# A change to a kernel

A Trainium2 kernel in raw Bass. Each change is traced through the code before it is run; then its result is given, and at the end why.

## The inputs

The reference program's inputs, by name, type and shape:

~~~text
x: float32 [50000, 256]
src: int32 [50000]
dst: int32 [50000]
edge_type_2: int32 [50000]
L0_gnn_W_rel: float32 [2, 256, 256]
L0_gnn_b_rel: float32 [2, 256]
L0_gnn_W_ih: float32 [1024, 256]
L0_gnn_b_ih: float32 [1024]
L0_gnn_b_hh: float32 [1024]
L0_gnn_W1: float32 [128, 256]
L0_gnn_b1: float32 [128]
L0_gnn_W2: float32 [128, 128]
L0_gnn_b2: float32 [128]
L0_gnn_W3: float32 [256, 128]
L0_gnn_b3: float32 [256]
~~~

## The kernel

This version passes the check below. Parts that the changes do not touch are left out, as marked.

~~~python
import concourse.bass as bass
from concourse import mybir
from contextlib import ExitStack
F32 = mybir.dt.float32
F16 = mybir.dt.float16
I32 = mybir.dt.int32
ALU = mybir.AluOpType
ACT = mybir.ActivationFunctionType
P = 128
D = 256
KH = D // P
NODES = 50000
# ... lines 13 to 15 left out
BLOCKS = 4
ROWS = 125
COLS = EDGES // BLOCKS // ROWS
PAIR = 2 * P
BLOCK_PAIRS = (ROWS * COLS + 2 * (PAIR - 1)) // PAIR
BLOCK_TILES = 2 * BLOCK_PAIRS
BLOCK_SLOTS = BLOCK_PAIRS * PAIR
PAIRS = BLOCKS * BLOCK_PAIRS
TILES = 2 * PAIRS
# ... lines 25 to 27 left out
PARTS = 3
SRC_LOW, DST_LOW = 5, 10
DST_HIGH = NODES.bit_length() - DST_LOW
# ... lines 31 to 36 stand in the diff
AGG_PART = AGG_ROWS // P * D
# ... lines 38 to 44 stand in the diff
CHUNKS = 6
WEIGHT_LOADS = 14
CHUNK_ROWS = [0, 512, 768, 128, 640, 896]
# ... lines 48 to 59 stand in the diff
    def slot(self, ring):
        assert self.unroll % ring == 0
        return self.u % ring
    def turn(self, ring):
        return self.j * (self.unroll // ring) + self.u // ring
# ... lines 65 to 70 stand in the diff
    def within(self, count):
        return not isinstance(self.j, int) or 0 <= self.n < count
# ... lines 73 to 86 stand in the diff
        ctx.enter_context(nc.allow_non_contiguous_dma(reason="bias columns, once"))
        def sb(name, shape, dt=F32):
            return ctx.enter_context(nc.sbuf_tensor(name, shape, dt))
        def sem(name):
            return ctx.enter_context(nc.semaphore(name))
        bank = [ctx.enter_context(nc.psum_tensor(f"bank{i}", [P, 512], F32)) for i in range(8)]
        agg = nc.dram_tensor("agg", (AGG_ROWS, D), F32).ap()
        dst_rows = nc.dram_tensor("dst_rows", (TILES, P), F32).ap()
        iotaf = sb("iotaf", [P, P])
        part_id = sb("part_id", [P, 1])
        ident = sb("ident", [P, P])
        ones = sb("ones", [P, P])
        ones16 = sb("ones16", [P, PAIR], F16)
        earlier = sb("earlier", [P, SAME_BLOCKS, P], F16)
# ... lines 101 to 103 left out
        src_slot = sb("src_slot", [P, TILES], I32)
        dst_slot = sb("dst_slot", [P, TILES])
        pair_rel = sb("pair_rel", [1, PAIRS], I32)
        REL_W = KH * 2 * D
        relT = sb("relT", [P, NUM_REL * REL_W], F16)
        relT_v = relT[:, :].rearrange("p (r k s o) -> p r k s o", r=NUM_REL, k=KH, s=2)
        ihT = sb("ihT", [P, KH, 2, CHUNKS * P], F16)
        w1T = sb("w1T", [P, 2, KH * RH], F16)
        w2T = sb("w2T", [P, 2, RH], F16)
        w3T = sb("w3T", [P, 2, D], F16)
        brel_parts = sb("brel_parts", [P, NUM_REL * D], F16)
# ... lines 115 to 129 left out
        s_hi = sb("s_hi", [P, 2, KH * PAIR], F16)
        s_lo = sb("s_lo", [P, 2, KH * PAIR], F16)
        h_hi = sb("h_hi", [P, 2, KH * PAIR], F16)
        h_lo = sb("h_lo", [P, 2, KH * PAIR], F16)
        m_hi = sb("m_hi", [P, 4, 2 * D], F16)
        m_lo = sb("m_lo", [P, 4, 2 * D], F16)
        same = sb("same", [P, 2, SAME_BLOCKS, P], F16)
        same_before = sb("same_before", [P, 2, SAME_BLOCKS, P], F16)
        count_tmp = sb("count_tmp", [P, 2, SAME_BLOCKS, P], F16)
        before = sb("before", [P, 4, 2])
# ... lines 140 to 143 left out
        def tmp(name, shape, dt=F32):
            return prep_ctx.enter_context(nc.sbuf_tensor(name, shape, dt))
        upper = tmp("upper", [P, P])
        zeros = tmp("zeros", [P, ZERO_W])
        edge_i = tmp("edge_i", [ROWS, 3, BLOCKS, COLS], I32)
        rel_f = tmp("rel_f", [ROWS, BLOCKS, COLS])
        is_rel = tmp("is_rel", [ROWS, 2, BLOCKS, COLS])
        cum = tmp("cum", [ROWS, 2, BLOCKS, COLS])
        row_total = tmp("row_total", [ROWS, 2 * BLOCKS])
        prefix = tmp("prefix", [P, 4 * BLOCKS])
        slot_a = tmp("slot_a", [ROWS, BLOCKS, COLS])
        slot_b = tmp("slot_b", [ROWS, BLOCKS, COLS])
        slot_i = tmp("slot_i", [ROWS, BLOCKS, COLS], I32)
        tile_i = tmp("tile_i", [ROWS, BLOCKS, COLS], I32)
        tile16 = tmp("tile16", [ROWS, BLOCKS * COLS], F16)
        lane16 = tmp("lane16", [ROWS, BLOCKS * COLS], F16)
        parts_i = tmp("parts_i", [ROWS, PARTS, BLOCKS * COLS], I32)
        mixed_i = tmp("mixed_i", [ROWS, 2, BLOCKS * COLS], I32)
        dst_1 = tmp("dst_1", [ROWS, BLOCKS * COLS], I32)
# ... lines 163 to 171 stand in the diff
        dst_plus = tmp("dst_plus", [P, BLOCKS * BLOCK_TILES])
        dst_mark = tmp("dst_mark", [P, BLOCKS * BLOCK_TILES])
        dst_row_sb = tmp("dst_row_sb", [BLOCK_TILES, BLOCKS, P])
        rel_nat = tmp("rel_nat", [P, NUM_REL, KH, D])
        ih_nat = tmp("ih_nat", [P, CHUNKS, D])
        w1_nat = tmp("w1_nat", [P, D])
        w2_nat = tmp("w2_nat", [P, RH])
        w3_nat = tmp("w3_nat", [P, KH, RH])
        brel_row = tmp("brel_row", [2, NUM_REL * D])
        brel_hi = tmp("brel_hi", [2, NUM_REL * D], F16)
        prep_ctx.close()
        agg_in = sb("agg_in", [P, 2, UT, D])
        a_hi = sb("a_hi", [P, 2, KH, UNIT], F16)
        a_lo = sb("a_lo", [P, 2, KH, UNIT], F16)
# ... lines 186 to 191 left out
        hn_hi = sb("hn_hi", [P, 2, KH, UNIT], F16)
        hn_lo = sb("hn_lo", [P, 2, KH, UNIT], F16)
        x1 = sb("x1", [P, UNIT])
        x1_hi = sb("x1_hi", [P, UNIT], F16)
        x1_lo = sb("x1_lo", [P, UNIT], F16)
        x2 = sb("x2", [P, UNIT])
        x2_hi = sb("x2_hi", [P, UNIT], F16)
        x2_lo = sb("x2_lo", [P, UNIT], F16)
        y = sb("y", [P, 2, UT, D])
        edges_in = sem("edges_in")
        weights_in = sem("weights_in")
        consts = sem("consts")
        zero_tile = sem("zero_tile")
        agg_zeroed = sem("agg_zeroed")
        prep = sem("prep")
        totals_ready = sem("totals_ready")
        prefix_ready = sem("prefix_ready")
        prefix_read = sem("prefix_read")
        hot_is_ready = sem("hot_is_ready")
        iota_ready = sem("iota_ready")
        hot_ready = sem("hot_ready")
        hot_last_ready = sem("hot_last_ready")
        hot_used = sem("hot_used")
        block_placed = sem("block_placed")
        block_out = sem("block_out")
        pair_rel_ready = sem("pair_rel_ready")
        src_slots_ready = sem("src_slots_ready")
        dst_slots_ready = sem("dst_slots_ready")
# ... lines 220 to 225 stand in the diff
        w_lo = sem("w_lo")
        bias_ready = sem("bias_ready")
        src_loaded = [sem(f"src_loaded{i}") for i in range(8)]
# ... lines 229 to 240 left out
        s_hi_ready = sem("s_hi_ready")
        s_ready = sem("s_ready")
# ... lines 243 to 278 left out
        def weight_groups():
# ... lines 280 to 284 left out
            for k in range(KH):
                for part in range(2):
                    cs = range(part * CHUNKS // 2, (part + 1) * CHUNKS // 2)
                    cols = slice(part * half, (part + 1) * half)
# ... lines 289 to 294 left out
            return groups
        GROUPS = weight_groups()
        W_BANK = [bank[4 + g % 4] for g in range(len(GROUPS))]
# ... lines 298 to 309 stand in the diff
            return t[bass.ds(unit_rows(u), UNIT), :].rearrange("(p t) d -> p t d", t=UT)
        block = ctx.enter_context(nc.Block())
        @block.sync
        def _(sp):
            for i, t in enumerate((src, dst, rel)):
                sp.dma_start(edge_i[:, i, :, :], t.rearrange("(b p c) -> p b c", b=BLOCKS, c=COLS)).then_inc(edges_in, 16)
            for r in range(NUM_REL):
                sp.dma_start(rel_nat[:, r, :, :], w_rel[r, :, :].rearrange("(c p) i -> p c i", p=P)).then_inc(weights_in, 16)
            for c in range(CHUNKS // KH):
                row = CHUNK_ROWS[c]
                sp.dma_start(ih_nat[:, c::CHUNKS // KH, :],
                             w_ih[row:row + D, :].rearrange("(h p) i -> p h i", p=P)).then_inc(weights_in, 16)
            sp.dma_start(w1_nat[:, :], w1).then_inc(weights_in, 16)
            sp.dma_start(w2_nat[:, :], w2).then_inc(weights_in, 16)
            sp.dma_start(w3_nat[:, :, :], w3.rearrange("(c p) i -> p c i", p=P)).then_inc(weights_in, 16)
            sp.wait_ge(zero_tile, 1)
            sp.wait_ge(edges_in, 48)
# ... lines 327 to 347 stand in the diff
                    wait_from(sp, same_ready, (g.n - 1) * 2)
# ... lines 349 to 354 stand in the diff
                k = at + 2
                if k.within(UNITS):
                    wait_from(sp, a_turned, k.n - 1)
                    sp.dma_start(agg_in[:, k.slot(2), :, :], unit_view(agg, k.n)).then_inc(agg_loaded[k.slot(2)], 16)
                k = at - 3
                if k.within(UNITS):
                    sp.wait_ge(x_added[k.slot(2)], 16 * (k.turn(2) + 1))
                    if isinstance(k.n, int) and k.n == UNITS - 1:
                        sp.wait_ge(stored[(k - 1).slot(2)], 16 * ((k - 1).turn(2) + 1))
                    sp.dma_start(unit_view(out, k.n), y[:, k.slot(2), :, :]).then_inc(stored[k.slot(2)], 16)
            run_steps(sp, -2, last=UNITS + 3, step=node_step, **NODE_RUN)
            for s in range(2):
                sp.wait_ge(stored[s], 16 * len(range(s, UNITS, 2)))
        @block.gpsimd
        def _(pool):
# ... lines 370 to 380 left out
            def step(at):
                if not at.odd:
                    return
                k = at - 4
                if k.within(PAIRS):
                    g = k.quad
                    pool.wait_ge(idx_ready, k.n + 1)
                    if isinstance(k.n, int) and g.n == 0:
                        pool.wait_ge(agg_zeroed, 16 * ZERO_DMAS)
                    pool.wait_ge(summed_ready, (g.n + 1) * 2)
                    wait_from(pool, scattered, g.n * 16 * QUAD)
                    pool.sem_inc(scatters_cleared, 1)
                    for t in range(QUAD):
                        e = k - 1 + t // 2
                        nc.gpsimd.indirect_dma_start(
                            out=agg[:, :],
                            out_offset=bass.IndirectOffsetOnAxis(ap=scatter_idx[:, e.slot(8), t % 2:t % 2 + 1], axis=0),
                            in_=summed[:, g.slot(4), t, :], in_offset=None, compute_op=ALU.add).then_inc(scattered, 16)
                for k in (at + 7, at + 8):
                    if k.within(PAIRS):
                        pool.wait_ge(src_loaded[k.slot(8)], 16 * (k.turn(8) + 1))
                        wait_from(pool, normed, k.n - 7)
                        pool.sem_inc(gathers_cleared, 1)
                        for t in range(2):
                            nc.gpsimd.indirect_dma_start(
                                out=xg[:, k.slot(8), t, :], out_offset=None, in_=x[:, :],
                                in_offset=bass.IndirectOffsetOnAxis(ap=src_ring[:, k.slot(8), t:t + 1], axis=0)
                            ).then_inc(gathered[k.slot(8)], 16)
            run_steps(pool, -8, last=PAIRS + 5, step=step, **EDGE_RUN)
            def node_step(at):
                k = at - 2
                if k.within(UNITS):
                    pool.wait_ge(y_ready, k.n + 1)
                    nc.gpsimd.dma_start(out=y[:, k.slot(2), :, :], in_=unit_view(x, k.n),
                                        accum_op=ALU.add).then_inc(x_added[k.slot(2)], 16)
            run_steps(pool, 2, last=UNITS + 2, step=node_step, **NODE_RUN)
        @block.scalar
        def _(act):
# ... lines 419 to 425 left out
            nc.scalar.copy(iota16[:, :, :], iotaf[0:ROWS, :].unsqueeze(2).to_broadcast([ROWS, P, BATCH])).then_inc(iota_ready, 1)
            for g, (_, targets) in enumerate(GROUPS):
                act.wait_ge(w_turned, g + 1)
                for lo, hi, to_hi, _, k in targets:
                    last = nc.scalar.copy(to_hi, part_view(W_BANK[g], lo, hi, k))
# ... lines 431 to 450 stand in the diff
                    g = k.quad
                    act.wait_ge(sum_done, g.n + 1)
                    wait_from(act, scattered, (g.n - 3) * 16 * QUAD)
                    for half in range(2):
                        nc.scalar.copy(summed[:, g.slot(4), half * 2:half * 2 + 2, :].rearrange("p t d -> p (t d)"),
                                       B_G[half][:, :]).then_inc(summed_ready, 1)
# ... lines 457 to 463 stand in the diff
                    for t in range(2):
                        blocks = same_span(2 * k.odd + t)
                        last = nc.scalar.activation(count_tmp[:, k.quad.slot(2), blocks, :],
                                                    same_before[:, k.quad.slot(2), blocks, :], ACT.Copy,
                                                    accum_out=before[:, k.slot(4), t:t + 1])
                    last.then_inc(before_ready, 1)
                k = at + 2
                if k.within(PAIRS):
                    act.wait_ge(var_ready, k.n + 1)
                    nc.scalar.activation(std[:, k.slot(2), :], mean_var[:, k.slot(4), :, 1], ACT.Sqrt,
                                         bias=eps[:, 0:1]).then_inc(std_ready, 1)
                k = at - 1
                if k.within(PAIRS):
                    act.wait_ge(h_done, k.n + 1)
                    nc.scalar.activation(h_hi[:, k.slot(2), :], B_H[k.slot(2)][:, :], ACT.Relu).then_inc(h_hi_ready, 1)
                k = at + 1
                if k.within(PAIRS):
                    act.wait_ge(shift_ready, k.n + 1)
                    for t in range(2):
# ... lines 483 to 488 stand in the diff
                    nc.scalar.activation(m_hi[:, k.slot(4), :], B_M[k.slot(2)][:, :], ACT.Relu).then_inc(m_hi_ready, 1)
            run_steps(act, -2, last=PAIRS + 5, step=step, **EDGE_RUN)
            def gate(k, c):
# ... lines 492 to 500 left out
            def node_step(at):
                if at.within(UNITS):
# ... lines 503 to 506 left out
                if k.within(UNITS):
                    act.wait_ge(x1_done, k.n + 1)
                    nc.scalar.activation(x1[:, :], N_X[:, :], ACT.Relu, bias=b1_col[:, 0:1]).then_inc(x1_f_ready, 1)
                if at.within(UNITS):
                    gate(at, 3)
                k = at + 1
                if k.within(UNITS):
# ... lines 514 to 516 left out
                if at.within(UNITS):
                    gate(at, 4)
                k = at - 1
                if k.within(UNITS):
                    act.wait_ge(x2_done, k.n + 1)
                    nc.scalar.activation(x2[:, :], N_X[:, :], ACT.Relu, bias=b2_col[:, 0:1]).then_inc(x2_f_ready, 1)
# ... lines 523 to 527 left out
        def _(dve):
            done = [0]
            def chained(ins):
                done[0] += 1
                ins.then_inc(prep, 1)
                dve.wait_ge(prep, done[0])
            nc.vector.memset(zeros[:, :], 0.0).then_inc(zero_tile, 1)
# ... lines 535 to 562 left out
            nc.vector.tensor_copy(prefix[:, :], bank[0][:, 0:4 * BLOCKS]).then_inc(prefix_read, 1)
            dve.wait_ge(prefix_read, 1)
            nc.vector.tensor_tensor(pair_rel[:, :].rearrange("p (b q) -> p b q", b=BLOCKS), pair_start[:, :, :],
                                    prefix[0:1, 2 * BLOCKS:3 * BLOCKS].unsqueeze(2).to_broadcast([1, BLOCKS, BLOCK_PAIRS]),
                                    ALU.is_ge).then_inc(pair_rel_ready, 1)
            for b in range(BLOCKS):
                nc.vector.tensor_scalar(slot_a[:, b, :], cum[:, 0, b, :], prefix[0:ROWS, b:b + 1],
                                        -1.0 - BLOCK_SLOTS, ALU.add, ALU.add)
                last = nc.vector.tensor_scalar(slot_b[:, b, :], cum[:, 1, b, :], prefix[0:ROWS, BLOCKS + b:BLOCKS + b + 1],
                                               -1.0, ALU.add, ALU.mult)
            chained(last)
            nc.vector.tensor_tensor(slot_a[:, :, :], slot_a[:, :, :], is_rel[:, 0, :, :], ALU.mult)
            chained(nc.vector.tensor_tensor(slot_b[:, :, :], slot_b[:, :, :], is_rel[:, 1, :, :], ALU.mult))
            chained(nc.vector.scalar_tensor_tensor(out=slot_i[:, :, :].rearrange("p b c -> p (b c)"),
                                                   in0=slot_a[:, :, :].rearrange("p b c -> p (b c)"),
                                                   scalar=float(BLOCK_SLOTS),
                                                   in1=slot_b[:, :, :].rearrange("p b c -> p (b c)"),
                                                   op0=ALU.add, op1=ALU.add))
            chained(nc.vector.tensor_scalar(tile_i[:, :, :], slot_i[:, :, :], 7, None, ALU.arith_shift_right))
            chained(nc.vector.tensor_copy(tile16[:, :], tile_i[:, :, :].rearrange("p b c -> p (b c)")))
            chained(nc.vector.tensor_scalar(tile_i[:, :, :], slot_i[:, :, :], P - 1, None, ALU.bitwise_and))
            nc.vector.tensor_copy(parts16[:, :, :], parts_i[:, 0:PARTS - 1, :])
            nc.vector.tensor_copy(last_part[:, :], parts_i[:, PARTS - 1, :])
            chained(nc.vector.tensor_copy(lane16[:, :], tile_i[:, :, :].rearrange("p b c -> p (b c)")))
            for g, (_, targets) in enumerate(GROUPS):
                dve.wait_ge(w_hi, g + 1)
                for lo, hi, to_hi, to_lo, k in targets:
                    last = nc.vector.tensor_tensor(to_lo, part_view(W_BANK[g], lo, hi, k), to_hi, ALU.subtract)
                last.then_inc(w_lo, 1)
            dve.wait_ge(weights_in, 16 * WEIGHT_LOADS)
            nc.vector.tensor_tensor(gate_b[:, :], bih_col[:, :], bhh_col[:, :], ALU.add)
            chained(nc.vector.tensor_copy(brel_hi[:, :], brel_row[:, :]))
            chained(nc.vector.tensor_tensor(brel_parts[0:2, :], brel_row[:, :], brel_hi[:, :], ALU.subtract))
# ... lines 596 to 644 stand in the diff
                    dve.wait_ge(stats_ready, k.n + 1)
                k = at - 3
                if k.within(PAIRS):
                    dve.wait_ge(m_hi_ready, k.n + 1)
                    nc.vector.scalar_tensor_tensor(out=m_lo[:, k.slot(4), :], in0=B_M[k.slot(2)][:, :], scalar=0.0,
# ... lines 650 to 652 left out
                if k.within(PAIRS):
                    for t in range(2):
                        last = nc.vector.bn_aggr(mean_var[:, k.slot(4), t, :], stats[:, k.slot(2), t, :])
                    last.then_inc(var_ready, 1)
# ... lines 657 to 663 stand in the diff
                if k.within(PAIRS):
                    g = k.quad
                    dve.wait_ge(dst_loaded[g.slot(2)], 16 * (g.turn(2) + 1))
                    if not at.within(PAIRS):
                        wait_from(dve, sum_done, g.n - 1)
                    for t in range(2):
                        blocks = same_span(2 * k.odd + t)
                        last = nc.vector.tensor_scalar(same[:, g.slot(2), blocks, :].rearrange("p a b -> p (a b)"),
                                                       dst_ring[:, g.slot(2), 0:(2 * k.odd + t + 1) * P],
                                                       dst_slot[:, bass.ds(k.n * 2 + t, 1)], None, ALU.is_equal)
                    last.then_inc(same_ready, 1)
                k = at - 1
                if k.within(PAIRS):
                    dve.wait_ge(h_hi_ready, k.n + 1)
                    nc.vector.scalar_tensor_tensor(out=h_lo[:, k.slot(2), :], in0=B_H[k.slot(2)][:, :], scalar=0.0,
# ... lines 679 to 681 left out
                if k.within(PAIRS):
# ... lines 683 to 685 left out
                if k.within(PAIRS):
                    dve.wait_ge(before_ready, k.n + 1)
                    nc.vector.scalar_tensor_tensor(out=idx_f[:, k.slot(4), :], in0=before[:, k.slot(4), :], scalar=SPARE,
                                                   in1=dst_slot[:, bass.ds(k.n * 2, 2)], op0=ALU.mult,
                                                   op1=ALU.add).then_inc(idx_f_ready, 1)
                k = at + 2
                if k.within(PAIRS):
                    dve.wait_ge(rstd_ready, k.n + 1)
                    nc.vector.scalar_tensor_tensor(out=shift[:, k.slot(2), :], in0=mean_var[:, k.slot(4), :, 0], scalar=-1.0,
                                                   in1=rstd[:, k.slot(2), :], op0=ALU.mult,
                                                   op1=ALU.mult).then_inc(shift_ready, 1)
                k = at + 3
                if k.within(PAIRS):
# ... lines 699 to 703 left out
                if k.within(PAIRS):
                    dve.wait_ge(same_ready, k.n + 1)
                    blocks = slice(same_span(2 * k.odd).start, same_span(2 * k.odd + 1).stop)
                    nc.vector.tensor_tensor(same_before[:, k.quad.slot(2), blocks, :].rearrange("p a b -> p (a b)"),
# ... lines 708 to 713 stand in the diff
                    if not k.odd:
                        wait_from(dve, scattered, (k.quad.n - 3) * 16 * QUAD)
                    nc.vector.tensor_tensor(scatter_idx[:, k.slot(8), :], idx_f[:, k.slot(4), :], spare_row[:, 2 * k.odd:2 * k.odd + 2],
                                            ALU.min).then_inc(idx_ready, 1)
            run_steps(dve, -3, last=PAIRS + 4, step=step, **EDGE_RUN)
            def cell_of(k, half):
                dve.wait_ge(gate_ready, k.n * CHUNKS + half * 3 + 2)
                nc.vector.tensor_tensor(cell[:, half, :], g_i[:, half, :], g_g[:, half, :], ALU.mult).then_inc(cell_ready, 1)
            def hidden(k, half):
                dve.wait_ge(tcell_ready, k.n * KH + half + 1)
                nc.vector.tensor_tensor(hn[:, half, :], g_o[:, half, :], tcell[:, half, :], ALU.mult).then_inc(hn_f_ready, 1)
# ... lines 725 to 731 left out
            def result(k, part):
                rows = slice(part * UT // 2, (part + 1) * UT // 2)
# ... lines 734 to 736 left out
                ins = nc.vector.tensor_tensor(y[:, k.slot(2), rows, :],
                                              N_Y[part][:, :].rearrange("p (t d) -> p t d", t=UT // 2),
                                              b3_all[:, :].unsqueeze(1).to_broadcast([P, UT // 2, D]), ALU.add)
                if part == 1:
                    ins.then_inc(y_ready, 1)
            def node_step(at):
# ... lines 743 to 762 left out
                if k.within(UNITS):
                    for h in range(KH):
                        dve.wait_ge(a_hi_ready, k.n * KH + h + 1)
                        last = nc.vector.scalar_tensor_tensor(out=a_lo[:, k.slot(2), h, :], in0=N_T[h][:, :],
                                                              scalar=AGG_SCALE, in1=a_hi[:, k.slot(2), h, :],
                                                              op0=ALU.mult, op1=ALU.subtract)
                    last.then_inc(a_ready, 1)
                if at.within(UNITS):
                    cell_of(at, 1)
                k = at - 1
                if k.within(UNITS):
# ... lines 774 to 777 left out
                if at.within(UNITS):
# ... lines 779 to 781 left out
            run_steps(dve, -1, last=UNITS + 2, step=node_step, **NODE_RUN)
        @block.tensor
        def _(pe):
            pe.wait_ge(ident_ready, 1)
            pe.wait_ge(totals_ready, 1)
            nc.tensor.matmul(bank[0][:, 0:2 * BLOCKS], upper[0:ROWS, :], row_total[:, :], start=True, stop=True)
            nc.tensor.matmul(bank[0][:, 2 * BLOCKS:4 * BLOCKS], ones[0:ROWS, :], row_total[:, :],
                             start=True, stop=True).then_inc(prefix_ready, 1)
            pe.wait_ge(weights_in, 16 * WEIGHT_LOADS)
            for g, (blocks, _) in enumerate(GROUPS):
                wait_from(pe, w_lo, g - 3)
# ... lines 793 to 830 stand in the diff
            def step(at):
                older, newer = (at - 2).within(PAIRS), (at - 1).within(PAIRS)
                rel_of = {}
                if older or newer:
                    first = at - 2 if older else at - 1
                    _, values = nc.values_load_multi_w_load_instructions(
                        pair_rel[0:1, bass.ds(first.n, older + newer)], engines=[mybir.EngineType.PE], min_val=0, max_val=1)
                    rel_of = dict(zip(([2] if older else []) + ([1] if newer else []), values))
# ... lines 839 to 848 stand in the diff
                if k.within(PAIRS):
                    r = rel_of[1]
                    pe.wait_ge(s_ready, k.n + 1)
                    for m in range(KH):
                        ps = B_H[k.slot(2)][:, m * PAIR:(m + 1) * PAIR]
                        nc.tensor.matmul(ps, brel_parts[:, bass.ds(r * D + m * P, P)], ones16[:, :], start=True, stop=False)
                        todo = []
                        for kk in range(KH):
                            w = [relT[:, bass.ds(r * REL_W + (kk * 2 + s) * D + m * P, P)] for s in range(2)]
                            v = [t[:, k.slot(2), kk * PAIR:(kk + 1) * PAIR] for t in (s_hi, s_lo)]
# ... lines 859 to 863 left out
                if k.within(PAIRS):
                    r = rel_of[2]
                    pe.wait_ge(h_ready, k.n + 1)
                    for t in range(2):
                        ps = B_M[k.slot(2)][:, t * D:(t + 1) * D]
                        nc.tensor.matmul(ps, ones16[:, 0:P], brel_parts[:, bass.ds(r * D, D)], start=True, stop=False)
                        todo = []
                        for kk in range(KH):
                            c = kk * PAIR + t * P
                            w = [relT[:, bass.ds(r * REL_W + (kk * 2 + s) * D, D)] for s in range(2)]
# ... lines 874 to 879 left out
                if k.within(PAIRS) and k.odd:
# ... lines 881 to 884 left out
                    for to in range(QUAD):
                        ps = B_G[to // 2][:, (to % 2) * D:(to % 2 + 1) * D]
# ... lines 887 to 889 left out
                            todo += [(same[:, g.slot(2), same_span(t).start + to, :], m[:, e.slot(4), (t % 2) * D:(t % 2 + 1) * D])
                                     for m in (m_hi, m_lo)]
# ... lines 892 to 897 stand in the diff
                wait_from(pe, gate_ready, k.n * CHUNKS + c - 2)
                if c == 0:
# ... lines 900 to 908 left out
            def turn_agg(k):
                pe.wait_ge(agg_loaded[k.slot(2)], 16 * (k.turn(2) + 1))
                wait_from(pe, a_ready, k.n)
                for h in range(KH):
                    for t in range(UT):
                        last = nc.tensor.transpose(N_T[h][:, t * P:(t + 1) * P],
                                                   agg_in[:, k.slot(2), t, h * P:(h + 1) * P], ident[:, :])
# ... lines 916 to 983 left out
~~~

## The check

Each version is built for the chip and then run in the instruction-level simulator with its race detector on. The run must end, and the outputs must be finite and agree with the reference within bounds. A version can fail by a data race, a semaphore race, a deadlock, NaN or inf, wrong values, a read of memory that it has not written, or a refusal by the build. The simulator fills memory that was never written with NaN and refuses most reads of bytes that still belong to an earlier tile.

## Change 1, to the kernel above

~~~diff
--- before.py
+++ after.py
@@ -31,6 +31,10 @@
 assert max(NODES.bit_length() - SRC_LOW, SRC_LOW + DST_HIGH, DST_LOW) <= 11
 BATCH = 4
 BATCHES = COLS // BATCH
+HOT_SLOTS = 4
+PLACE_FROM = [None, 8, 56, 104]
+DECODE_AT = [None, 32, 80, 128]
+assert all(DECODE_AT[b] - PLACE_FROM[b] == BATCHES - 1 for b in range(1, BLOCKS))
 SPARE = 65536.0
 FAR = 1.0e6
 AGG_ROWS = (-(-(NODES + QUAD * P) // P) + 1) * P
@@ -38,7 +42,8 @@
 ZERO_REPS = 48
 ZERO_W = AGG_PART // ZERO_REPS
 assert ZERO_W * ZERO_REPS == AGG_PART
-ZERO_DMAS = 6
+ZERO_DMAS = 24
+ZERO_EARLY = 11
 UNIT = 512
 UT = UNIT // P
 UNITS = -(-NODES // UNIT)
@@ -48,12 +53,12 @@
 RH = D // 2
 AGG_SCALE = 2.0 ** -6
 class At:
-    def __init__(self, j, u, unroll):
-        self.j, self.u, self.unroll = j, u, unroll
+    def __init__(self, j, u, unroll, near=0):
+        self.j, self.u, self.unroll, self.near = j, u, unroll, near
     def __add__(self, off):
-        return At(self.j, self.u + off, self.unroll)
+        return At(self.j, self.u + off, self.unroll, self.near)
     def __sub__(self, off):
-        return At(self.j, self.u - off, self.unroll)
+        return At(self.j, self.u - off, self.unroll, self.near)
     @property
     def n(self):
         return self.j * self.unroll + self.u
@@ -65,6 +70,14 @@
     @property
     def odd(self):
         return self.u % 2
+    def is_(self, n):
+        return isinstance(self.j, int) and self.n == n
+    def batch(self):
+        for b in range(1, BLOCKS):
+            first = self.near + self.u
+            if PLACE_FROM[b] <= first < PLACE_FROM[b] + BATCHES:
+                return b, self.n - PLACE_FROM[b] + b * BATCHES, (first - PLACE_FROM[b] + b * BATCHES) % HOT_SLOTS
+        return None
     @property
     def quad(self):
         return At(self.j, self.u // 2, self.unroll // 2)
@@ -73,14 +86,19 @@
 def wait_from(eng, sem, value):
     if not isinstance(value, int) or value > 0:
         eng.wait_ge(sem, value)
-def run_steps(eng, first, loop_from, loop_to, last, unroll, step):
-    for n in range(first, loop_from):
+def run_steps(eng, first, loops, last, unroll, step):
+    n = first
+    for lo, hi in loops:
+        while n < lo:
+            step(At(0, n, unroll))
+            n += 1
+        with eng.Fori(lo // unroll, hi // unroll) as j:
+            for u in range(unroll):
+                step(At(j, u, unroll, lo))
+        n = hi
+    while n < last:
         step(At(0, n, unroll))
-    with eng.Fori(loop_from // unroll, loop_to // unroll) as j:
-        for u in range(unroll):
-            step(At(j, u, unroll))
-    for n in range(loop_to, last):
-        step(At(0, n, unroll))
+        n += 1
 def build(nc, x, src, dst, rel, w_rel, b_rel, w_ih, b_ih, b_hh, w1, b1, w2, b2, w3, b3, out):
     ctx = ExitStack()
     with ctx:
@@ -163,9 +181,9 @@
         parts16 = tmp("parts16", [ROWS, PARTS - 1, BLOCKS * COLS], F16)
         last_part = tmp("last_part", [ROWS, BLOCKS * COLS])
         iota16 = tmp("iota16", [ROWS, P, BATCH], F16)
-        hot_lane = tmp("hot_lane", [ROWS, 2, P, BATCH], F16)
-        hot_is = tmp("hot_is", [ROWS, 2, BLOCK_TILES, BATCH], F16)
-        hot_tile = tmp("hot_tile", [ROWS, 2, PARTS, BLOCK_TILES, BATCH], F16)
+        hot_lane = tmp("hot_lane", [ROWS, HOT_SLOTS, P, BATCH], F16)
+        hot_is = tmp("hot_is", [ROWS, HOT_SLOTS, BLOCK_TILES, BATCH], F16)
+        hot_tile = tmp("hot_tile", [ROWS, HOT_SLOTS, PARTS, BLOCK_TILES, BATCH], F16)
         placed = tmp("placed", [P, PARTS, BLOCKS * BLOCK_TILES], I32)
         src_rest = tmp("src_rest", [P, BLOCKS * BLOCK_TILES], I32)
         dst_high = tmp("dst_high", [P, BLOCKS * BLOCK_TILES], I32)
@@ -220,6 +238,7 @@
         dst_turned = sem("dst_turned")
         dst_row_ready = sem("dst_row_ready")
         dst_rows_stored = sem("dst_rows_stored")
+        bank_cleared = sem("bank_cleared")
         ident_ready = sem("ident_ready")
         w_turned = sem("w_turned")
         w_hi = sem("w_hi")
@@ -298,12 +317,14 @@
         def part_view(b, lo, hi, k):
             v = b[:, lo:hi]
             return v.rearrange("p (k o) -> p k o", k=k) if k > 1 else v
-        B_T, B_H, B_M, B_G = (bank[0:2], bank[2:4], bank[4:6], bank[6:8])
+        B_T, B_P, B_H, B_M, B_G = (bank[0], bank[1], bank[2:4], bank[4:6], bank[6:8])
         N_T, N_C, N_X, N_Y = (bank[0:2], bank[2:5], bank[5], bank[6:8])
-        EDGE_RUN = dict(loop_from=16, loop_to=PAIRS - 16, unroll=8)
-        NODE_RUN = dict(loop_from=4, loop_to=UNITS - 4, unroll=2)
+        EDGE_RUN = dict(loops=((16, 32), (40, 56), (56, 80), (88, 104), (104, 128), (136, PAIRS - 16)), unroll=8)
+        NODE_RUN = dict(loops=((4, UNITS - 4),), unroll=2)
         def same_span(t):
             return slice(t * (t + 1) // 2, (t + 1) * (t + 2) // 2)
+        ROWS_COL = PARTS * BLOCK_TILES
+        assert ROWS_COL + P <= 512
         def unit_rows(u):
             return min(u * UNIT, NODES - UNIT) if isinstance(u, int) else u * UNIT
         def unit_view(t, u):
@@ -327,21 +348,34 @@
             sp.wait_ge(weights_in, 16 * WEIGHT_LOADS)
             agg_z = agg.rearrange("(p r) d -> p (r d)", p=P).rearrange("p (n w) -> p n w", w=ZERO_W)
             per = ZERO_REPS // ZERO_DMAS
-            for i in range(ZERO_DMAS):
+            def zero_piece(i):
+                if i >= 2:
+                    sp.wait_ge(agg_zeroed, 16 * (i - 1))
                 sp.dma_start(agg_z[:, i * per:(i + 1) * per, :],
-                              zeros[:, :].unsqueeze(1).to_broadcast([P, per, ZERO_W])).then_inc(agg_zeroed, 16)
+                             zeros[:, :].unsqueeze(1).to_broadcast([P, per, ZERO_W])).then_inc(agg_zeroed, 16)
+            def store_rows(b):
+                sp.wait_ge(dst_row_ready, b + 1)
+                sp.dma_start(dst_rows[b * BLOCK_TILES:(b + 1) * BLOCK_TILES, :],
+                             dst_row_sb[:, b, :]).then_inc(dst_rows_stored, 16)
+            for i in range(ZERO_EARLY):
+                zero_piece(i)
             sp.wait_ge(src_slots_ready, 1)
             def step(at):
+                for b in range(1, BLOCKS):
+                    if at.is_(DECODE_AT[b] + 4):
+                        sp.wait_ge(src_slots_ready, b + 1)
+                    if at.is_(DECODE_AT[b] + 6):
+                        store_rows(b)
+                    if at.is_(DECODE_AT[b] + 7):
+                        sp.wait_ge(dst_rows_stored, 16 * (b + 1))
                 k = at + 10
                 if k.within(PAIRS):
                     wait_from(sp, gathered[k.slot(8)], k.turn(8) * 32)
                     sp.dma_start(src_ring[:, k.slot(8), :],
                                  src_slot[:, bass.ds(k.n * 2, 2)]).then_inc(src_loaded[k.slot(8)], 16)
                 k = at
-                if isinstance(k.n, int) and k.n == 0:
-                    sp.wait_ge(dst_row_ready, 1)
-                    sp.dma_start(dst_rows.rearrange("(b t) p -> t b p", b=BLOCKS),
-                                 dst_row_sb[:, :, :]).then_inc(dst_rows_stored, 16)
+                if at.is_(0):
+                    store_rows(0)
                     sp.wait_ge(dst_rows_stored, 16)
                 if k.within(PAIRS) and not k.odd:
                     g = k.quad
@@ -349,6 +383,9 @@
                     sp.dma_start(dst_ring[:, g.slot(2), :],
                                  dst_rows[bass.ds(g.n * QUAD, QUAD), :].rearrange("t p -> (t p)").partition_broadcast(P)
                                  ).then_inc(dst_loaded[g.slot(2)], 16)
+                for i in range(ZERO_EARLY, ZERO_DMAS):
+                    if at.is_(i - ZERO_EARLY):
+                        zero_piece(i)
             run_steps(sp, -10, last=PAIRS, step=step, **EDGE_RUN)
             sp.wait_ge(scattered, 32 * PAIRS)
             def node_step(at):
@@ -431,20 +468,18 @@
                 last.then_inc(w_hi, 1)
             def times_last_part(n, q):
                 act.wait_ge(hot_is_ready, n + 1)
-                wait_from(act, hot_used, n - 1)
+                wait_from(act, hot_used, n - HOT_SLOTS + 1)
                 for c in range(BATCH):
                     last = nc.scalar.activation(hot_tile[:, q, PARTS - 1, :, c], hot_is[:, q, :, c], ACT.Copy,
                                                 scale=last_part[:, bass.ds(n * BATCH + c, 1)])
                 last.then_inc(hot_last_ready, 1)
-            for n in range(2):
-                times_last_part(n, n % 2)
-            with act.Fori(1, BLOCKS * BATCHES // 2) as g:
-                for q in range(2):
-                    times_last_part(g * 2 + q, q)
-            for b in range(BLOCKS):
+            def copy_block(b):
                 act.wait_ge(block_placed, b + 1)
                 nc.scalar.copy(placed[:, :, b * BLOCK_TILES:(b + 1) * BLOCK_TILES],
-                               bank[b][:, 0:PARTS * BLOCK_TILES].rearrange("p (n t) -> p n t", n=PARTS)).then_inc(block_out, 1)
+                               B_P[:, 0:PARTS * BLOCK_TILES].rearrange("p (n t) -> p n t", n=PARTS)).then_inc(block_out, 1)
+            for n in range(BATCHES):
+                times_last_part(n, n % HOT_SLOTS)
+            copy_block(0)
             def step(at):
                 k = at - 4
                 if k.within(PAIRS) and k.odd:
@@ -457,7 +492,7 @@
                 k = at
                 if k.within(PAIRS):
                     act.wait_ge(s_turned, k.n + 1)
-                    nc.scalar.activation(s_hi[:, k.slot(2), :], B_T[k.slot(2)][:, :], ACT.Relu).then_inc(s_hi_ready, 1)
+                    nc.scalar.activation(s_hi[:, k.slot(2), :], B_T[:, :], ACT.Relu).then_inc(s_hi_ready, 1)
                 k = at - 3
                 if k.within(PAIRS):
                     act.wait_ge(same_before_ready, k.n + 1)
@@ -483,6 +518,12 @@
                         last = nc.scalar.activation(xn[:, k.slot(2), t, :], xg[:, k.slot(8), t, :], ACT.Identity,
                                                     bias=shift[:, k.slot(2), t:t + 1], scale=rstd[:, k.slot(2), t:t + 1])
                     last.then_inc(normed, 1)
+                for b in range(1, BLOCKS):
+                    if at.is_(DECODE_AT[b] + 2):
+                        copy_block(b)
+                if (at - 1).batch():
+                    _, n, q = (at - 1).batch()
+                    times_last_part(n, q)
                 k = at - 2
                 if k.within(PAIRS):
                     act.wait_ge(m_done, k.n + 1)
@@ -596,49 +637,41 @@
             nc.vector.tensor_copy(brel_parts[0:1, :], brel_hi[0:1, :]).then_inc(bias_ready, 1)
             def over(ap, width):
                 return ap.unsqueeze(1).to_broadcast([ROWS, width, BATCH])
-            def is_tile(n, q):
-                wait_from(dve, hot_ready, n - 1)
-                wait_from(dve, hot_last_ready, n - 1)
+            def hot_batch(n, q):
+                wait_from(dve, hot_last_ready, n - HOT_SLOTS + 1)
                 nc.vector.tensor_tensor(hot_is[:, q, :, :], iota16[:, 0:BLOCK_TILES, :],
                                         over(tile16[:, bass.ds(n * BATCH, BATCH)], BLOCK_TILES),
                                         ALU.is_equal).then_inc(hot_is_ready, 1)
-            def times_parts(n, q):
+                wait_from(dve, hot_used, n - HOT_SLOTS + 1)
+                nc.vector.tensor_tensor(hot_lane[:, q, :, :], iota16[:, :, :],
+                                        over(lane16[:, bass.ds(n * BATCH, BATCH)], P), ALU.is_equal)
                 dve.wait_ge(hot_is_ready, n + 1)
-                wait_from(dve, hot_used, n - 1)
                 nc.vector.tensor_tensor(hot_tile[:, q, 0:PARTS - 1, :, :],
                                         hot_is[:, q, :, :].unsqueeze(1).to_broadcast([ROWS, PARTS - 1, BLOCK_TILES, BATCH]),
                                         parts16[:, :, bass.ds(n * BATCH, BATCH)].unsqueeze(2).to_broadcast(
-                                            [ROWS, PARTS - 1, BLOCK_TILES, BATCH]), ALU.mult)
-                nc.vector.tensor_tensor(hot_lane[:, q, :, :], iota16[:, :, :],
-                                        over(lane16[:, bass.ds(n * BATCH, BATCH)], P),
-                                        ALU.is_equal).then_inc(hot_ready, 1)
+                                            [ROWS, PARTS - 1, BLOCK_TILES, BATCH]), ALU.mult).then_inc(hot_ready, 1)
+            def decode_block(b):
+                t = slice(b * BLOCK_TILES, (b + 1) * BLOCK_TILES)
+                dve.wait_ge(block_out, b + 1)
+                nc.vector.tensor_scalar(src_rest[:, t], placed[:, 1, t], DST_HIGH, None, ALU.arith_shift_right)
+                chained(nc.vector.tensor_scalar(dst_high[:, t], placed[:, 1, t], (1 << DST_HIGH) - 1, None, ALU.bitwise_and))
+                nc.vector.scalar_tensor_tensor(out=src_slot[:, t], in0=placed[:, 0, t], scalar=float(1 << SRC_LOW),
+                                               in1=src_rest[:, t], op0=ALU.mult, op1=ALU.add).then_inc(src_slots_ready, 1)
+                chained(nc.vector.scalar_tensor_tensor(out=dst_plus[:, t], in0=dst_high[:, t], scalar=float(1 << DST_LOW),
+                                                       in1=placed[:, 2, t], op0=ALU.mult, op1=ALU.add))
+                chained(nc.vector.tensor_scalar(dst_mark[:, t], dst_plus[:, t], 0.0, FAR, ALU.is_equal, ALU.mult))
+                nc.vector.scalar_tensor_tensor(out=dst_slot[:, t], in0=dst_plus[:, t], scalar=-1.0,
+                                               in1=dst_mark[:, t], op0=ALU.add, op1=ALU.add).then_inc(dst_slots_ready, 1)
+            def copy_rows(b):
+                dve.wait_ge(dst_turned, b + 1)
+                nc.vector.tensor_copy(dst_row_sb[:, b, :],
+                                      B_P[0:BLOCK_TILES, ROWS_COL:ROWS_COL + P]).then_inc(dst_row_ready, 1)
+                dve.wait_ge(dst_slots_ready, b + 1)
             dve.wait_ge(iota_ready, 1)
-            is_tile(0, 0)
-            for n in range(2):
-                is_tile(n + 1, (n + 1) % 2)
-                times_parts(n, n % 2)
-            with dve.Fori(1, BLOCKS * BATCHES // 2 - 1) as g:
-                for q in range(2):
-                    is_tile(g * 2 + q + 1, (q + 1) % 2)
-                    times_parts(g * 2 + q, q)
-            is_tile(BLOCKS * BATCHES - 1, 1)
-            for n in range(BLOCKS * BATCHES - 2, BLOCKS * BATCHES):
-                times_parts(n, n % 2)
-            dve.wait_ge(block_out, BLOCKS)
-            nc.vector.tensor_scalar(src_rest[:, :], placed[:, 1, :], DST_HIGH, None, ALU.arith_shift_right)
-            chained(nc.vector.tensor_scalar(dst_high[:, :], placed[:, 1, :], (1 << DST_HIGH) - 1, None, ALU.bitwise_and))
-            nc.vector.scalar_tensor_tensor(out=src_slot[:, :], in0=placed[:, 0, :], scalar=float(1 << SRC_LOW),
-                                           in1=src_rest[:, :], op0=ALU.mult, op1=ALU.add).then_inc(src_slots_ready, 1)
-            chained(nc.vector.scalar_tensor_tensor(out=dst_plus[:, :], in0=dst_high[:, :], scalar=float(1 << DST_LOW),
-                                                   in1=placed[:, 2, :], op0=ALU.mult, op1=ALU.add))
-            chained(nc.vector.tensor_scalar(dst_mark[:, :], dst_plus[:, :], 0.0, FAR, ALU.is_equal, ALU.mult))
-            nc.vector.scalar_tensor_tensor(out=dst_slot[:, :], in0=dst_plus[:, :], scalar=-1.0,
-                                           in1=dst_mark[:, :], op0=ALU.add, op1=ALU.add).then_inc(dst_slots_ready, 1)
-            dve.wait_ge(dst_turned, 1)
-            for b in range(BLOCKS):
-                last = nc.vector.tensor_copy(dst_row_sb[:, b, :], bank[4][0:BLOCK_TILES, b * P:(b + 1) * P])
-            last.then_inc(dst_row_ready, 1)
-            dve.wait_ge(dst_slots_ready, 1)
+            for n in range(BATCHES):
+                hot_batch(n, n % HOT_SLOTS)
+            decode_block(0)
+            copy_rows(0)
             def step(at):
                 k = at + 2
                 if k.within(PAIRS):
@@ -657,7 +690,7 @@
                 k = at
                 if k.within(PAIRS):
                     dve.wait_ge(s_hi_ready, k.n + 1)
-                    nc.vector.scalar_tensor_tensor(out=s_lo[:, k.slot(2), :], in0=B_T[k.slot(2)][:, :], scalar=0.0,
+                    nc.vector.scalar_tensor_tensor(out=s_lo[:, k.slot(2), :], in0=B_T[:, :], scalar=0.0,
                                                    in1=s_hi[:, k.slot(2), :], op0=ALU.max,
                                                    op1=ALU.subtract).then_inc(s_ready, 1)
                 k = at - 2
@@ -708,6 +741,14 @@
                                             same[:, k.quad.slot(2), blocks, :].rearrange("p a b -> p (a b)"),
                                             earlier[:, blocks, :].rearrange("p a b -> p (a b)"),
                                             ALU.mult).then_inc(same_before_ready, 1)
+                for b in range(1, BLOCKS):
+                    if at.is_(DECODE_AT[b] + 3):
+                        decode_block(b)
+                    if at.is_(DECODE_AT[b] + 5):
+                        copy_rows(b)
+                if at.batch():
+                    _, n, q = at.batch()
+                    hot_batch(n, q)
                 k = at - 3
                 if k.within(PAIRS):
                     dve.wait_ge(idx_f_ready, k.n + 1)
@@ -793,38 +834,30 @@
                 for i, w in enumerate(blocks):
                     last = nc.tensor.transpose(W_BANK[g][:, i * P:(i + 1) * P], w, ident[:, :])
                 last.then_inc(w_turned, 1)
-            def place(n, b, q):
+            def place(n, q):
                 pe.wait_ge(hot_ready, n + 1)
                 pe.wait_ge(hot_last_ready, n + 1)
                 for c in range(BATCH):
-                    last = nc.tensor.matmul(bank[b][:, 0:PARTS * BLOCK_TILES], hot_lane[:, q, :, c],
+                    last = nc.tensor.matmul(B_P[:, 0:PARTS * BLOCK_TILES], hot_lane[:, q, :, c],
                                             hot_tile[:, q, :, :, c].rearrange("p n t -> p (n t)"), start=False, stop=False)
                 last.then_inc(hot_used, 1)
-            def clear(b, start):
-                return nc.tensor.matmul(bank[b][:, 0:PARTS * BLOCK_TILES], zeros[:, 0:P],
+            def clear(start):
+                return nc.tensor.matmul(B_P[:, 0:PARTS * BLOCK_TILES], zeros[:, 0:P],
                                         zeros[:, 0:PARTS * BLOCK_TILES], start=start, stop=not start)
+            def turn_rows(b):
+                pe.wait_ge(dst_slots_ready, b + 1)
+                nc.tensor.transpose(B_P[0:BLOCK_TILES, ROWS_COL:ROWS_COL + P],
+                                    dst_slot[:, b * BLOCK_TILES:(b + 1) * BLOCK_TILES], ident[:, :]).then_inc(dst_turned, 1)
             pe.wait_ge(zero_tile, 1)
             pe.wait_ge(prefix_read, 1)
-            for b in range(BLOCKS):
-                clear(b, True)
-                first, end = b * BATCHES, (b + 1) * BATCHES
-                if first % 2:
-                    place(first, b, 1)
-                with pe.Fori((first + 1) // 2, end // 2) as g:
-                    for q in range(2):
-                        place(g * 2 + q, b, q)
-                if end % 2:
-                    place(end - 1, b, 0)
-                clear(b, False).then_inc(block_placed, 1)
+            clear(True)
+            for n in range(BATCHES):
+                place(n, n % HOT_SLOTS)
+            clear(False).then_inc(block_placed, 1)
             pe.wait_ge(w_lo, len(GROUPS))
-            pe.wait_ge(dst_slots_ready, 1)
-            for b in range(BLOCKS):
-                last = nc.tensor.transpose(bank[4][0:BLOCK_TILES, b * P:(b + 1) * P],
-                                           dst_slot[:, b * BLOCK_TILES:(b + 1) * BLOCK_TILES], ident[:, :])
-            last.then_inc(dst_turned, 1)
+            turn_rows(0)
             pe.wait_ge(bias_ready, 1)
             pe.wait_ge(pair_rel_ready, 1)
-            pe.wait_ge(dst_row_ready, 1)
             def products(parts):
                 (a_h, a_l), (b_h, b_l) = parts
                 return (a_h, b_h), (a_l, b_h), (a_h, b_l)
@@ -839,10 +872,11 @@
                 k = at
                 if k.within(PAIRS):
                     pe.wait_ge(normed, k.n + 1)
+                    wait_from(pe, s_ready, k.n)
                     for h in range(KH):
                         for t in range(2):
                             c = h * PAIR + t * P
-                            last = nc.tensor.transpose(B_T[k.slot(2)][:, c:c + P],
+                            last = nc.tensor.transpose(B_T[:, c:c + P],
                                                        xn[:, k.slot(2), t, h * P:(h + 1) * P], ident[:, :])
                     last.then_inc(s_turned, 1)
                 k = at - 1
@@ -892,6 +926,18 @@
                         for i, (lhs, rhs) in enumerate(todo):
                             last = nc.tensor.matmul(ps, lhs, rhs, start=i == 0, stop=i == len(todo) - 1)
                     last.then_inc(sum_done, 1)
+                for b in range(1, BLOCKS):
+                    if at.is_(PLACE_FROM[b] - 1 if b == 1 else DECODE_AT[b - 1] + 6):
+                        pe.wait_ge(dst_row_ready, b)
+                        pe.wait_ge(block_out, b)
+                        clear(True)
+                    if at.is_(DECODE_AT[b] + 2):
+                        clear(False).then_inc(block_placed, 1)
+                    if at.is_(DECODE_AT[b] + 4):
+                        turn_rows(b)
+                if (at - 2).batch():
+                    _, n, q = (at - 2).batch()
+                    place(n, q)
             run_steps(pe, 0, last=PAIRS + 4, step=step, **EDGE_RUN)
             pe.wait_ge(summed_ready, PAIRS)
             def chunk(k, c):
~~~

### Trace

1. The diff, in order.
   - Constants: `HOT_SLOTS`, `PLACE_FROM`, `DECODE_AT`; `ZERO_DMAS` 6 to 24, `ZERO_EARLY = 11`.
   - `At` gains `near`, `is_` and `batch`. `run_steps` takes several loops.
   - `hot_lane`, `hot_is`, `hot_tile` go from 2 slots to 4. The new semaphore `bank_cleared` appears in no printed use.
   - `B_T` becomes bank 0 alone and `B_P` is bank 1. `EDGE_RUN` has six loops.
   - SP: zeroing is split between the prologue and steps 0 to 12, and row stores go per block.
   - ACT: `times_last_part` and `copy_block` run inside the steps; `s_hi` reads the single `B_T`.
   - DVE: `hot_batch`, `decode_block` and `copy_rows` run inside the steps; `s_lo` reads `B_T`.
   - PE: `place`, `clear` and `turn_rows` run on `B_P`; `B_T` transposes gain a wait on `s_ready`.

2. Numbers. The assertion gives `BATCHES - 1 = 24`, so `BATCHES` = 25, `COLS` = 100, `BLOCK_PAIRS` = 13010 // 256 = 50, `BLOCK_TILES` = 100, `PAIRS` = 200. `ROWS_COL` = 300, and 300 + 128 = 428 fits 512 columns. `ZERO_REPS // ZERO_DMAS` = 2, and 24 pieces of 2 cover all 48.

3. Bank 0. Can PE overwrite `B_T` before pair k-1 is read? PE waits `s_ready >= k.n`. That increment sits on DVE's `s_lo`, which itself waited `s_hi_ready`, so both readers of pair k-1 are finished. At k = 0 the earlier reader is the prefix copy, covered by `pe.wait_ge(prefix_read, 1)`. Closed.

4. Bank 1. `clear(True)` starts the group, places use `start=False`, and `clear(False)` raises `block_placed`. ACT copies, then raises `block_out`. DVE waits for it, decodes, and raises `dst_slots_ready`; PE transposes only afterwards. The clear at step 7 waits `dst_row_ready` 1 and `block_out` 1. By the Trainium skill's PSUM page, start clears the bank's written bits, so old transpose bits do not matter. This handoff of the bank is ordered.

5. Zeroing on SP. The prologue issues pieces 0 to 10. Step s then issues piece 11 + s, so piece 23 belongs to step 12. In each step the piece comes last, after `wait_from(sp, gathered[k.slot(8)], k.turn(8) * 32)` with k = s + 10.
   - Step 0: k = 10, slot 2, turn 1, needs 32, which is pair 2.
   - Step 9: k = 19, slot 3, turn 2, needs 64, which is pairs 3 and 11.
   - Step 10: k = 20, slot 4, turn 2, needs 64, which is pairs 4 and 12.
   - Step 12: k = 22, slot 6, needs pair 14.

6. Who gathers pair 12? Pool acts at odd `at` only, gathering at+7 and at+8. At -7 it gathers pairs 0 and 1; at 3, pairs 10 and 11; at 5, pairs 12 and 13. Each pair adds 2 × 16 = 32 to its slot's semaphore.
   At 5 the scatter branch precedes the gathers: k = 1, `g.n == 0`, so `pool.wait_ge(agg_zeroed, 16 * ZERO_DMAS)` asks for 384.

7. Can `agg_zeroed` reach 384 without pair 12? SP can get through step 9 at best, having issued pieces 0 to 20. That is 21 × 16 = 336. At step 10 SP waits `gathered[4] >= 64`, whose second 32 comes only from pair 12. Pool issues pair 12 only after 384. SP waits for Pool and Pool waits for SP. `gathered` is incremented in the printed code only by these gathers, and `agg_zeroed` only by SP's pieces. The old code issued all six pieces before the steps, so this cycle is new. It does not depend on timing.

8. Is the Pool branch perhaps reached later? `k.within(PAIRS)` is true for k = 1, the prologue runs straight to 16, and `isinstance(k.n, int)` holds. The wait is emitted at step 5, and queue order puts the gathers of 12 and 13 behind it. The cycle stands.

9. `batch()` in the loops. For block 1, loop (16, 32) has `near` = 16. ACT's `(at - 1)` at u = 0 gives first = 15, inside 8..32, and PE's `(at - 2)` gives 14, also inside. Both are fine.
   For block 2, loop (56, 80) has `near` = 56. ACT at u = 0 gives first = 55, outside 56..80, so no code is emitted for that u. That is right on the first trip but wrong at 64 and 72. PE emits nothing at u = 0 and 1, so it misses steps 64, 65, 72 and 73.

10. The consequence by counts. Before block 2 `hot_used` is 50. PE places at steps 58 to 63 (56), then at 66 to 71 (62), then not at 72 or 73. DVE at step 72 runs n = 72 - 56 + 50 = 66 and waits `hot_used >= 66 - 4 + 1` = 63. That needs PE's step 74, whose `wait_from(pe, s_ready, 74)` needs DVE's step 73. This is a second certain cycle, and block 3's loop (104, 128) has the same shape. It lies well behind the first.

11. Hot slots before the first stop. `hot_batch` n = 4 reuses slot 0 after `hot_last_ready >= 1` for `hot_is`, and after `hot_used >= 1` for `hot_lane` and `hot_tile`. ACT's n = 4 waits `hot_used >= 1`. DVE's own read of `hot_is` for n = 0 lies ahead of it in the queue, and its `hot_ready` was met by PE before `hot_used` reached 1, but the `hot_is` write waits only for `hot_last_ready`. Does that leave DVE's read of slot 0 unordered with DVE's later write? The Trainium skill says VectorE is strict FIFO and that the next op does not start until the pipe empties, and three whole batches lie between with their own waits on `hot_is_ready`, so the read has passed.

12. Weighing. The bank 0 and bank 1 handoffs close. The Pool/SP cycle at Pool step 5 and SP step 10 is met on every schedule and early. The skipped batches at steps 64 and 72 would stop the engines later in any case. The forecast is a hang, with Pool held on `agg_zeroed` at 384 while at most 336 arrives.

Verdict before the run: it deadlocks (chance of passing: 3 in 100).

### Result

The version failed with a semaphore race.

~~~text
SemaphoreRace: SP (I-69) waits for semaphore $104 agg_zeroed >= 16, which can be met by SP (I-66) (incremented it to 16) and also by SP (I-67) (incremented it to 32): on hardware the wait may pass after either.
~~~

## Trying a fix

I-66 and I-67 are zeroing pieces 0 and 1. I-69 is piece 2's `sp.wait_ge(agg_zeroed, 16 * (i - 1))`, which asks for 16 while both are in flight, so either can supply it. The change's throttle set this off. A wait must count every piece issued; waiting before even pieces for `16 * i` keeps two in flight.

Behind it lie the cycles of trace steps 7 and 10. All pieces must be issued before SP step 10, and `(56, 80)` and `(104, 128)` must leave their first eight steps static, because `batch` judges all trips by the first. PE also raises `block_placed` at `DECODE_AT[b] + 2` before placing the last batch, since `at - 2` equals `DECODE_AT[b]` there; the placement must come first.

~~~diff
--- before.py
+++ after.py
@@ -320,5 +320,5 @@
         B_T, B_P, B_H, B_M, B_G = (bank[0], bank[1], bank[2:4], bank[4:6], bank[6:8])
         N_T, N_C, N_X, N_Y = (bank[0:2], bank[2:5], bank[5], bank[6:8])
-        EDGE_RUN = dict(loops=((16, 32), (40, 56), (56, 80), (88, 104), (104, 128), (136, PAIRS - 16)), unroll=8)
+        EDGE_RUN = dict(loops=((16, 32), (40, 56), (64, 80), (88, 104), (112, 128), (136, PAIRS - 16)), unroll=8)
         NODE_RUN = dict(loops=((4, UNITS - 4),), unroll=2)
         def same_span(t):
@@ -350,6 +350,6 @@
             per = ZERO_REPS // ZERO_DMAS
             def zero_piece(i):
-                if i >= 2:
-                    sp.wait_ge(agg_zeroed, 16 * (i - 1))
+                if i > 0 and i % 2 == 0:
+                    sp.wait_ge(agg_zeroed, 16 * i)
                 sp.dma_start(agg_z[:, i * per:(i + 1) * per, :],
                              zeros[:, :].unsqueeze(1).to_broadcast([P, per, ZERO_W])).then_inc(agg_zeroed, 16)
@@ -385,5 +385,5 @@
                                  ).then_inc(dst_loaded[g.slot(2)], 16)
                 for i in range(ZERO_EARLY, ZERO_DMAS):
-                    if at.is_(i - ZERO_EARLY):
+                    if at.is_((i - ZERO_EARLY) // 2):
                         zero_piece(i)
             run_steps(sp, -10, last=PAIRS, step=step, **EDGE_RUN)
@@ -927,4 +927,7 @@
                             last = nc.tensor.matmul(ps, lhs, rhs, start=i == 0, stop=i == len(todo) - 1)
                     last.then_inc(sum_done, 1)
+                if (at - 2).batch():
+                    _, n, q = (at - 2).batch()
+                    place(n, q)
                 for b in range(1, BLOCKS):
                     if at.is_(PLACE_FROM[b] - 1 if b == 1 else DECODE_AT[b - 1] + 6):
@@ -936,7 +939,4 @@
                     if at.is_(DECODE_AT[b] + 4):
                         turn_rows(b)
-                if (at - 2).batch():
-                    _, n, q = (at - 2).batch()
-                    place(n, q)
             run_steps(pe, 0, last=PAIRS + 4, step=step, **EDGE_RUN)
             pe.wait_ge(summed_ready, PAIRS)
~~~

Every zeroing wait now counts all pieces issued before it. The 13 late pieces leave SP in steps 0 to 6, before it needs pair 12, so 384 arrives. Loops starting at 64 and 112 emit every batch on each trip, and each block's last placement precedes `block_placed`. The risks are the 16 extra static steps per engine, left-out waits in the pipeline, and some further ordering fault that the early stop hid. A pass is more likely than not. Chance of passing: 77 in 100.

The patched version passed the check.

The run confirms the patched version as a whole, not on a chip; no run tested the wait, the zeroing steps, the loop bounds or the `place` order alone. The race is cured, but each even piece now waits for the whole previous pair, so the rolling overlap is lost. "A wait must count every piece issued" is too strong: a semaphore per in-flight slot would do, as would cures other than static steps.

## Why change 1 failed

The Trainium skill's DMA page gives the rule: a DMA's 16 comes from engines that finish independently, so two DMAs in flight on one semaphore can fill a count before either has landed. For this wait alone only the checker objects: the pieces write disjoint slices from constant `zeros`, so an early pass merely loosens the throttle. Before the change, six unthrottled pieces had only a full-total wait printed.

The trace in hindsight. Step 5 went wrong by omission. It counted the pieces per step and examined `wait_from(sp, gathered[k.slot(8)], k.turn(8) * 32)`, but never tested the added `sp.wait_ge(agg_zeroed, 16 * (i - 1))`, which comes in the prologue, ahead of every step. Step 12 therefore ranked a later failure first.

The cycle of steps 6 to 8 recounts correctly: 336 of 384, with `gathered[4] >= 64` at SP step 10. So do the skipped batches of steps 9 and 10. Neither was run by itself. The patched version issues the last piece in SP step 6 and starts those loops at 64 and 112, and it passed.

Step 4 called the handoff of bank 1 ordered without placing `clear(False)` in its step. For block 1, both it and the last `place` fall in PE step 34, and the failing version issues `clear(False)` first. The patched version swaps them; no run shows that fault alone.

Step 11 leaned on the pipeline drain, though the page it names adds that an op that is not held starts earlier. Its conclusion stands on the waits on `hot_is_ready` that it also names.

To carry over. When a change adds a throttling wait between DMAs that share one semaphore, run the first such wait by hand and count the DMAs in flight: with several in flight and unordered, a threshold that counts some of them but not all does not say which has landed.
